# A change to a kernel

A Trainium2 kernel in raw Bass. Each change is traced through the code before it is run; then its result is given, and at the end why.

## The inputs

From the reference program:

~~~python
kernel_name = 'mk_rec_standalone_d1_rec_r8_585824'
_drawn_inputs = setup_inputs
def setup_inputs(seed: int=0):
    np.random.seed(seed)
    _w = jnp.asarray
    def _rec_inputs():
        import jax
        import jax.numpy as jnp
        _rk = jax.random.key(seed)
        r_x = -0.000154596 + 0.999967 * jax.random.normal(jax.random.fold_in(_rk, 1), (2048, 64, 128), jnp.float32)
        return r_x
    r_x = _rec_inputs()
    def _L0_rec_setup():
        import jax, jax.numpy as jnp
        import numpy as np
        B, F, E = (2048, 64, 128)
        ATT_D, HEADS = (32, 4)
        def _split_heads(t):
            b, f, _ = t.shape
            return t.reshape(b, f, HEADS, ATT_D).transpose(2, 0, 1, 3)
        key = jax.random.key(seed)
        k0, k1, k2, k3, k4 = jax.random.split(key, 5)
        return {'x': jax.random.normal(k0, (B, F, E), dtype=jnp.float32), 'W_query': jax.random.normal(k1, (E, ATT_D * HEADS), dtype=jnp.float32) * 0.05, 'W_key': jax.random.normal(k2, (E, ATT_D * HEADS), dtype=jnp.float32) * 0.05, 'W_value': jax.random.normal(k3, (E, ATT_D * HEADS), dtype=jnp.float32) * 0.05, 'W_res': jax.random.normal(k4, (E, ATT_D * HEADS), dtype=jnp.float32) * 0.05}
    _L0_rec_all = _L0_rec_setup()
    _L0_rec_in = {k: v for k, v in _L0_rec_all.items() if k in ('W_query', 'W_key', 'W_value', 'W_res')}
    del _L0_rec_all
    return {'r_x': r_x, 'L0_rec_W_query': _L0_rec_in['W_query'], 'L0_rec_W_key': _L0_rec_in['W_key'], 'L0_rec_W_value': _L0_rec_in['W_value'], 'L0_rec_W_res': _L0_rec_in['W_res']}
def setup_inputs(seed=0):
    import zlib
    import numpy as np
    out = dict(_drawn_inputs(seed))
    spreads = {}
    factors = {}
    for name, (base, spread) in spreads.items():
        noise = np.random.default_rng([zlib.crc32(name.encode()), seed]).standard_normal(out[name].shape)
        drawn = base * np.exp(spread * noise) if base else spread * noise
        out[name] = jnp.asarray(drawn.astype(out[name].dtype))
    for name, factor in factors.items():
        out[name] = (out[name] * factor).astype(out[name].dtype)
    return out
~~~

## The kernel

This version passes the check below.

~~~python
from contextlib import ExitStack
import concourse.bass as bass
from concourse import mybir
F32 = mybir.dt.float32
F32R = mybir.dt.float32r
ALU = mybir.AluOpType
ACT = mybir.ActivationFunctionType
AX_X = mybir.AxisListType.X
P = 128
HEADS = 4
D = 32
F = 64
BLK = 32
PAIRS = 2
SEQS = 2
TILES = 4
HALF = 2
BANK = 512
TOK = TILES * P
HTOK = HALF * P
VW = D + 1
O_AT = TILES * F
RING = 4
def attention_program(nc, x, w_query, w_key, w_value, w_res, out):
    B, _, E = x.shape
    COLS = HEADS * D
    assert E == P and COLS == P and x.shape[1] == F and F * SEQS == P
    N = B // (SEQS * TILES)
    assert N * SEQS * TILES == B and N % RING == 0 and N > 2 * RING
    x_blocks = x.rearrange("(n u s) (g t) (b i) -> n b t (u s g) i", u=TILES, s=SEQS, t=BLK, i=BLK)
    out_bodies = out.rearrange("(n u s) f e -> n (s f) u e", u=TILES, s=SEQS)
    with ExitStack() as ctx:
        def sb(name, shape, dt=F32):
            return ctx.enter_context(nc.sbuf_tensor(name, shape, dt))
        def banks(name, n=1):
            return ctx.enter_context(nc.psum_tensor(name, [P, n * BANK], F32))
        def sem(name):
            return ctx.enter_context(nc.semaphore(name))
        ident = sb("ident", [P, P])
        w_raw = sb("w_raw", [P, 4, COLS])
        w_hi = sb("w_hi", [P, 4, COLS], F32R)
        w_lo = sb("w_lo", [P, 4, COLS], F32R)
        x_in = sb("x_in", [P, 2, TOK])
        x_t = sb("x_t", [P, TOK])
        x_hi = [sb(f"x_hi{n}", [P, TOK], F32R) for n in range(RING)]
        x_lo = [sb(f"x_lo{n}", [P, TOK], F32R) for n in range(RING)]
        y = sb("y", [P, 2, TILES, COLS])
        qk = sb("qk", [P, 2, 2, HTOK])
        vr = [sb(f"vr{n}", [P, 2, 4, HALF, PAIRS, VW]) for n in range(RING)]
        v_diag = [sb(f"v_diag{n}", [P, SEQS, 2, HALF, PAIRS, 2, VW]) for n in range(2)]
        row_max = sb("row_max", [P, HEADS * TILES])
        shifted = sb("shifted", [P, TILES, HEADS, F])
        probs = sb("probs", [P, TILES, HEADS, F])
        probs_t = sb("probs_t", [P, 2, HALF * PAIRS, P])
        inv_sum = sb("inv_sum", [P, TILES, HEADS])
        attn = sb("attn", [P, 2, TILES, HEADS, D])
        ps_so = banks("ps_so", HEADS)
        ps_qk, ps_vr, ps_pt = banks("ps_qk"), banks("ps_vr"), banks("ps_pt")
        w_loaded = sem("w_loaded")
        x_loaded = [sem(f"x_loaded{n}") for n in range(2)]
        y_stored = [sem(f"y_stored{n}") for n in range(2)]
        ident_zero, ident_ready = sem("ident_zero"), sem("ident_ready")
        ones_ready, diag_zero = sem("ones_ready"), sem("diag_zero")
        whi_ready, wlo_ready = sem("whi_ready"), sem("wlo_ready")
        xt_done, xhi_ready, xlo_ready = sem("xt_done"), sem("xhi_ready"), sem("xlo_ready")
        s_done, max_ready, shifted_ready, probs_ready = sem("s_done"), sem("max_ready"), sem("shifted_ready"), sem("probs_ready")
        v_moved = sem("v_moved")
        o_done, inv_ready, attn_ready, y_ready = sem("o_done"), sem("inv_ready"), sem("attn_ready"), sem("y_ready")
        qk_done, qk_ready = sem("qk_done"), sem("qk_ready")
        vr_done, vr_ready = sem("vr_done"), sem("vr_ready")
        pt_done, pt_ready, sum_ready = sem("pt_done"), sem("pt_ready"), sem("sum_ready")
        block = ctx.enter_context(nc.Block())
        def run(step):
            for i in range(N + 3):
                step(i, i % RING)
        def run_looped(engine, step):
            for i in range(RING):
                step(i, i)
            with engine.Fori(1, N // RING - 1) as ring:
                for n in range(RING):
                    step(ring * RING + n, n)
            for i in range(N - RING, N + 2):
                step(i, i % RING)
        def has(i):
            return not isinstance(i, int) or 0 <= i < N
        def halves(i, a):
            return i * 2 + a + 1
        def dma_count(i, n, each):
            return (i - n % 2) * (8 * each) + 16 * each
        @block.sync
        def _(sp):
            def load(i, n):
                for b in range(E // BLK):
                    sp.dma_start(x_in[b * BLK:(b + 1) * BLK, n % 2].rearrange("t (c i) -> t c i", i=BLK),
                                 x_blocks[i, b]).then_inc(x_loaded[n % 2], 16)
            def step(i, n):
                if has(i + 4):
                    sp.wait_ge(xt_done, i + 3)
                    load(i + 4, n)
                if has(i - 3):
                    sp.wait_ge(y_ready, i - 2)
                    sp.dma_start(out_bodies[i - 3], y[:, (n + 1) % 2]).then_inc(y_stored[(n + 1) % 2], 16)
            for i in range(4):
                if i >= 2:
                    sp.wait_ge(xt_done, i - 1)
                load(i, i)
            run(step)
            for n in range(2):
                sp.wait_ge(y_stored[n], 8 * N)
        @block.gpsimd
        def _(pool):
            def step(i, n):
                if has(i - 2):
                    pool.wait_ge(attn_ready, i - 1)
                    if has(i - 4):
                        pool.wait_ge(y_stored[n % 2], dma_count(i - 4, n, 1))
                    for a in range(2):
                        nc.gpsimd.tensor_tensor(
                            y[:, n % 2, a * HALF:(a + 1) * HALF].rearrange("k t (p j d) -> k j (t p) d", j=2, d=D),
                            attn[:, n % 2, a * HALF:(a + 1) * HALF].rearrange("k t (p j) d -> k j (t p) d", j=2),
                            vr[(n + 2) % RING][:, a, 2:4, :, :, 0:D].rearrange("k j t p d -> k j (t p) d"),
                            ALU.add).then_inc(sum_ready, 1)
                if has(i):
                    pool.wait_ge(vr_ready, halves(i, 1))
                    if has(i - 2):
                        pool.wait_ge(o_done, i - 1)
                    if has(i - 2):
                        pool.wait_ge(sum_ready, halves(i - 2, 1))
                    for j in range(2):
                        for m, seq in enumerate((1 - j, j)):
                            nc.gpsimd.tensor_copy(
                                v_diag[n % 2][j * F:(j + 1) * F, seq, :, :, :, j].rearrange("k a t p d -> k a (t p) d"),
                                vr[n][seq * F:(seq + 1) * F, :, j].rearrange("k a t p d -> k a (t p) d"),
                            ).then_inc(v_moved, 1)
                            if m == 0 or j == 1:
                                pool.wait_ge(v_moved, i * 4 + j * 2 + m + 1)
            nc.gpsimd.memset(ident[:, :], 0.0).then_inc(ident_zero, 1)
            for n in range(RING):
                last = nc.gpsimd.memset(vr[n][:, :, :, :, :, :], 1.0)
            last.then_inc(ones_ready, 1)
            for n in range(2):
                last = nc.gpsimd.memset(v_diag[n][:, :, :, :, :, :, :], 0.0)
            last.then_inc(diag_zero, 1)
            pool.wait_ge(diag_zero, 1)
            pool.wait_ge(ident_zero, 1)
            nc.gpsimd.affine_select(out=ident[:, :], in_=ident[:, :], compare_op=ALU.not_equal, fill=1.0, base=0,
                                    pattern=[[-1, P]], channel_multiplier=1).then_inc(ident_ready, 1)
            run(step)
        @block.tensor
        def _(pe):
            def project_qk(i, n, a):
                pe.wait_ge(xlo_ready, i + 1)
                if a == 1 or has(i - 1):
                    pe.wait_ge(qk_ready, halves(i, a) - 1)
                tok = slice(a * HTOK, (a + 1) * HTOK)
                for w in range(2):
                    ps = ps_qk[:, w * HTOK:(w + 1) * HTOK]
                    nc.tensor.matmul(ps, w_hi[:, w, :], x_hi[n][:, tok], start=True, stop=False)
                    nc.tensor.matmul(ps, w_lo[:, w, :], x_hi[n][:, tok], start=False, stop=False)
                    last = nc.tensor.matmul(ps, w_hi[:, w, :], x_lo[n][:, tok], start=False, stop=True)
                last.then_inc(qk_done, 1)
            def project_vr(i, n, a):
                if a == 1 or has(i - 1):
                    pe.wait_ge(vr_ready, halves(i, a) - 1)
                w_vr_hi = w_hi[:, 2:4, :].rearrange("p w c -> p (w c)")
                w_vr_lo = w_lo[:, 2:4, :].rearrange("p w c -> p (w c)")
                for t in range(HALF):
                    ps = ps_vr[:, t * 2 * COLS:(t + 1) * 2 * COLS]
                    tok = slice((a * HALF + t) * P, (a * HALF + t + 1) * P)
                    nc.tensor.matmul(ps, x_hi[n][:, tok], w_vr_hi, start=True, stop=False)
                    nc.tensor.matmul(ps, x_hi[n][:, tok], w_vr_lo, start=False, stop=False)
                    last = nc.tensor.matmul(ps, x_lo[n][:, tok], w_vr_hi, start=False, stop=True)
                last.then_inc(vr_done, 1)
            def score(i, a):
                for u in range(a * HALF, (a + 1) * HALF):
                    for s in range(SEQS):
                        for h in range(HEADS):
                            b = u % HALF * SEQS + s
                            rows, at = slice(h * D, (h + 1) * D), h * BANK + u * F
                            last = nc.tensor.matmul(
                                ps_so[s * F:(s + 1) * F, at:at + F], qk[rows, a, 0, b * F:(b + 1) * F],
                                qk[rows, a, 1, b * F:(b + 1) * F], start=True, stop=True)
                return last
            def transpose_probs(i, a):
                if a == 1 or has(i - 1):
                    pe.wait_ge(pt_ready, halves(i, a) - 1)
                for t in range(HALF):
                    for p in range(PAIRS):
                        c, pair = t * PAIRS + p, probs[:, a * HALF + t, p * 2:p * 2 + 2, :].rearrange("q j f -> q (j f)")
                        last = nc.tensor.transpose(ps_pt[:, c * P:(c + 1) * P], pair, ident[:, :])
                last.then_inc(pt_done, 1)
            def weigh_values(i, n):
                for a in range(2):
                    for t in range(HALF):
                        for p in range(PAIRS):
                            for s in range(SEQS):
                                at = (a * HALF + t) * BANK + O_AT + p * 2 * VW
                                last = nc.tensor.matmul(
                                    ps_so[s * F:(s + 1) * F, at:at + 2 * VW],
                                    probs_t[:, a, t * PAIRS + p, s * F:(s + 1) * F],
                                    v_diag[n % 2][:, s, a, t, p].rearrange("k j d -> k (j d)"), start=True, stop=True)
                last.then_inc(o_done, 1)
            def step(i, n):
                if has(i):
                    if has(i - 1):
                        pe.wait_ge(shifted_ready, i)
                    if has(i - 3):
                        pe.wait_ge(attn_ready, i - 2)
                    pe.wait_ge(qk_ready, halves(i, 0))
                    score(i, 0)
                if has(i - 2):
                    pe.wait_ge(pt_ready, halves(i - 2, 1))
                    pe.wait_ge(v_moved, (i - 2) * 4 + 4)
                    if not has(i):
                        pe.wait_ge(shifted_ready, N)
                        pe.wait_ge(attn_ready, i - 2)
                    weigh_values(i - 2, n)
                if has(i):
                    pe.wait_ge(qk_ready, halves(i, 1))
                    score(i, 1).then_inc(s_done, 1)
                if has(i - 1):
                    pe.wait_ge(probs_ready, i)
                    transpose_probs(i - 1, 0)
                if has(i + 1):
                    project_qk(i + 1, (n + 1) % RING, 0)
                if has(i):
                    project_vr(i, n, 0)
                if has(i - 1):
                    transpose_probs(i - 1, 1)
                if has(i + 1):
                    project_qk(i + 1, (n + 1) % RING, 1)
                if has(i):
                    project_vr(i, n, 1)
            pe.wait_ge(ident_ready, 1)
            pe.wait_ge(wlo_ready, 1)
            project_qk(0, 0, 0)
            project_qk(0, 0, 1)
            run_looped(pe, step)
        @block.scalar
        def _(act):
            def copy_qk(i, a):
                act.wait_ge(qk_done, halves(i, a))
                if has(i - 1):
                    act.wait_ge(s_done, i)
                nc.scalar.copy(qk[:, a].rearrange("p w t -> p (w t)"), ps_qk[:, :]).then_inc(qk_ready, 1)
            def copy_vr(i, n, a):
                act.wait_ge(vr_done, halves(i, a))
                if has(i - 4):
                    act.wait_ge(v_moved, (i - 4) * 4 + 4)
                    act.wait_ge(sum_ready, halves(i - 4, a))
                nc.scalar.copy(
                    vr[n][:, a, :, :, :, 0:D],
                    ps_vr[:, :].rearrange("k (t j p d) -> k j t p d", t=HALF, j=4, p=PAIRS)).then_inc(vr_ready, 1)
            def clip(i, n):
                act.wait_ge(sum_ready, halves(i, 1))
                nc.scalar.activation(y[:, n].rearrange("k t c -> k (t c)"), y[:, n].rearrange("k t c -> k (t c)"),
                                     ACT.Relu).then_inc(y_ready, 1)
            def copy_pt(i, a):
                act.wait_ge(pt_done, halves(i, a))
                if has(i - 1):
                    act.wait_ge(o_done, i)
                nc.scalar.copy(probs_t[:, a].rearrange("p c q -> p (c q)"), ps_pt[:, :]).then_inc(pt_ready, 1)
            def step(i, n):
                if has(i - 3):
                    clip(i - 3, (n + 1) % 2)
                if has(i - 1):
                    copy_pt(i - 1, 0)
                if has(i + 1):
                    copy_qk(i + 1, 0)
                if has(i):
                    copy_vr(i, n, 0)
                if has(i - 1):
                    copy_pt(i - 1, 1)
                if has(i + 1):
                    copy_qk(i + 1, 1)
                if has(i):
                    act.wait_ge(shifted_ready, i + 1)
                    if has(i - 1):
                        act.wait_ge(pt_done, halves(i - 1, 1))
                    nc.scalar.activation(probs[:, :].rearrange("q u h f -> q (u h f)"),
                                         shifted[:, :].rearrange("q u h f -> q (u h f)"),
                                         ACT.Exp).then_inc(probs_ready, 1)
                    copy_vr(i, n, 1)
            for w, weight in enumerate((w_query, w_key)):
                act.dma_start(w_raw[:, w, :], weight).then_inc(w_loaded, 16)
            for w, weight in ((2, w_value), (3, w_res)):
                for j in range(2):
                    act.dma_start(w_raw[:, w, j * F:(j + 1) * F].rearrange("e (p d) -> e p d", p=PAIRS),
                                  weight.rearrange("e (p j d) -> e j p d", p=PAIRS, j=2)[:, j]).then_inc(w_loaded, 16)
            act.wait_ge(w_loaded, 96)
            nc.scalar.copy(w_hi[:, :, :], w_raw[:, :, :]).then_inc(whi_ready, 1)
            act.wait_ge(ones_ready, 1)
            copy_qk(0, 0)
            copy_qk(0, 1)
            run(step)
        @block.vector
        def _(dve):
            def split_x(i, n):
                dve.wait_ge(x_loaded[n % 2], dma_count(i, n, 4))
                if has(i - 1):
                    dve.wait_ge(xlo_ready, i)
                nc.vector.transpose(x_t[:, :], x_in[:, n % 2]).then_inc(xt_done, 1)
                dve.wait_ge(xt_done, i + 1)
                if has(i - 4):
                    dve.wait_ge(vr_done, halves(i - 4, 1))
                nc.vector.tensor_copy(x_hi[n][:, :], x_t[:, :]).then_inc(xhi_ready, 1)
                dve.wait_ge(xhi_ready, i + 1)
                nc.vector.tensor_tensor(x_lo[n][:, :], x_t[:, :], x_hi[n][:, :].bitcast(F32),
                                        ALU.subtract).then_inc(xlo_ready, 1)
            def step(i, n):
                bank = ps_so[:, :].rearrange("q (h c) -> q h c", h=HEADS)
                scores = bank[:, :, 0:O_AT].rearrange("q h (u f) -> q h u f", f=F)
                heads = bank[:, :, O_AT:O_AT + HEADS * VW].rearrange("q u (h d) -> q u h d", d=VW)
                if has(i):
                    dve.wait_ge(s_done, i + 1)
                    nc.vector.reduce_max(row_max[:, :].rearrange("q (h u) -> q h u", h=HEADS), scores,
                                         AX_X).then_inc(max_ready, 1)
                    dve.wait_ge(max_ready, i + 1)
                    if has(i - 1):
                        dve.wait_ge(probs_ready, i)
                    nc.vector.tensor_tensor(shifted[:, :].rearrange("q u h f -> q h u f"), scores,
                                            row_max[:, :].rearrange("q (h u) -> q h u", h=HEADS).unsqueeze(3)
                                            .to_broadcast([P, HEADS, TILES, F]),
                                            ALU.subtract).then_inc(shifted_ready, 1)
                if has(i - 2):
                    dve.wait_ge(o_done, i - 1)
                    nc.vector.reciprocal(inv_sum[:, :, :], heads[:, :, :, D]).then_inc(inv_ready, 1)
                    dve.wait_ge(inv_ready, i - 1)
                    if has(i - 4):
                        dve.wait_ge(sum_ready, halves(i - 4, 1))
                    nc.vector.tensor_tensor(
                        attn[:, n % 2], heads[:, :, :, 0:D],
                        inv_sum[:, :, :].unsqueeze(3).to_broadcast([P, TILES, HEADS, D]),
                        ALU.mult).then_inc(attn_ready, 1)
                if has(i + 2):
                    split_x(i + 2, (n + 2) % RING)
            dve.wait_ge(whi_ready, 1)
            nc.vector.tensor_tensor(w_lo[:, :, :], w_raw[:, :, :], w_hi[:, :, :].bitcast(F32),
                                    ALU.subtract).then_inc(wlo_ready, 1)
            split_x(0, 0)
            split_x(1, 1)
            run(step)
_INS = ["r_x", "L0_rec_W_query", "L0_rec_W_key", "L0_rec_W_value", "L0_rec_W_res"]
def kernel(**inputs):
    import numpy as _np
    import concourse.bacc as _bacc
    from concourse import mybir as _mybir
    from concourse.bass_utils import run_bass_kernel_spmd as _run
    nc = _bacc.Bacc("TRN2", target_bir_lowering=False, num_devices=1)
    arrays, args = {}, []
    for name in _INS:
        a = _np.ascontiguousarray(inputs[name])
        arrays[f"in_{name}_dram"] = a
        args.append(nc.dram_tensor(f"in_{name}_dram", a.shape, _mybir.dt.from_np(a.dtype), kind="ExternalInput").ap())
    shape = inputs["r_x"].shape
    out = nc.dram_tensor("out_0_dram", shape, _mybir.dt.float32, kind="ExternalOutput").ap()
    attention_program(nc, *args, out)
    r = _run(nc, [arrays], core_ids=[0])
    return r.results[0]["out_0_dram"]
~~~

## The check

Each version is built for the chip and then run in the instruction-level simulator with its race detector on. The run must end, and the outputs must be finite and agree with the reference within bounds. A version can fail by a data race, a semaphore race, a deadlock, NaN or inf, wrong values, a read of memory that it has not written, or a refusal by the build. The simulator fills memory that was never written with NaN and refuses most reads of bytes that still belong to an earlier tile.

## Change 1, to the kernel above

~~~diff
--- before.py
+++ after.py
@@ -206,8 +206,9 @@
                         pe.wait_ge(shifted_ready, i)
                     if has(i - 3):
                         pe.wait_ge(attn_ready, i - 2)
-                    pe.wait_ge(qk_ready, halves(i, 0))
+                    pe.wait_ge(qk_ready, halves(i, 1))
                     score(i, 0)
+                    score(i, 1).then_inc(s_done, 1)
                 if has(i - 2):
                     pe.wait_ge(pt_ready, halves(i - 2, 1))
                     pe.wait_ge(v_moved, (i - 2) * 4 + 4)
@@ -215,9 +216,6 @@
                         pe.wait_ge(shifted_ready, N)
                         pe.wait_ge(attn_ready, i - 2)
                     weigh_values(i - 2, n)
-                if has(i):
-                    pe.wait_ge(qk_ready, halves(i, 1))
-                    score(i, 1).then_inc(s_done, 1)
                 if has(i - 1):
                     pe.wait_ge(probs_ready, i)
                     transpose_probs(i - 1, 0)
~~~

### Trace

1. The diff.
 - Hunk 1, PE `step`: the wait before `score(i, 0)` rises from `halves(i, 0)` = 2i+1 to `halves(i, 1)` = 2i+2. `score(i, 1).then_inc(s_done, 1)` now follows at once. It touches `qk[:, 1]`, `ps_so` columns 0..255 of all four banks, `qk_ready` and `s_done`.
 - Hunk 2: the old wait and `score(i, 1)` after `weigh_values(i - 2, n)` are removed. That call writes `ps_so` from column `O_AT` = 256.

2. Can the raised wait form a cycle? `qk_ready` 2i+2 comes from `copy_qk(i, 1)` in ACT step i-1. Ahead of it on ACT stand `clip(i-4)`, `copy_pt(i-2, ·)`, `copy_qk(i, 0)` and `copy_vr(i-1, 0)`. Their inputs are `pt_done`, `qk_done` and `vr_done` from PE step i-1, `o_done` i-2 from `weigh_values(i-3)` in PE step i-1, and `s_done` = i from step i-1. For i=0, two prologue `copy_qk` calls give 2. For i=2 the wait is 6, met from PE step 1. A middle trip, i=500, waits for 1002, from PE step 499. For i=N-1 it waits for 2N, from step N-2. Nothing requires PE step i itself, so the cycle does not exist.

3. Does the earlier second score read valid `qk`? `copy_qk(i, 1)` is the second increment of the pair, and ACT is a strict FIFO queue, so 2i+2 covers both halves. The next overwrite, `copy_qk(i+1, a)`, waits for `s_done` i+1, carried by the last score matmul. The Trainium skill (TensorE page) states that matmuls start and complete in program order, so every read of `qk` by both scores precedes it.

4. Are the score columns free? `pe.wait_ge(shifted_ready, i)` precedes both calls, and the subtract of trip i-1 is the last reader of the old scores. `attn_ready` i-2 covers the attention reads of trip i-3 in the same banks. Both waits stand before the moved call.

5. What did `s_done` promise before? The old order was `score(i,0)`, `weigh_values(i-2)`, `score(i,1)` with the increment. In-order completion meant that `s_done` = i+1 also proved `weigh_values(i-2)` finished. Now the increment fires with `weigh_values(i-2)` still to be issued.

6. Who relied on that? DVE does `dve.wait_ge(s_done, i + 1)`, then `reduce_max` over `scores = bank[:, :, 0:O_AT]`, all 128 partitions and banks h=0..3; then, after `max_ready`, the subtract reads the same area. `weigh_values` uses `at = (a * HALF + t) * BANK + O_AT + p * 2 * VW`: a,t give banks 0..3, columns 256..387, rows 0..63 and 64..127. The bytes are disjoint, but bank and quadrants are the same.

7. By trips: at i=0 and i=1 `has(i-2)` is false, so there is no overlap. At i=2 PE issues both scores, `s_done` reaches 3, then PE waits `pt_ready` 2 and `v_moved` 4 and issues `weigh_values(0)` into banks 0..3. DVE in step 2 needs only `s_done` 3 before reading banks 0..3. Does any PE wait hold `weigh_values(0)` behind that read? `pt_ready` = 2 comes from ACT `copy_pt(0, 1)` and `v_moved` = 4 from the pool's trip 0; neither needs `shifted_ready` 3. `shifted_ready` N is waited only under `if not has(i)`, so not here. Does DVE wait for `o_done` first? Only after the subtract, in its `has(i - 2)` part. Nothing orders the two. A middle trip, i=500, has the same pattern: `s_done` 501 releases the reads of trip 500 beside `weigh_values(498)`. The last scored trip, i=N-1, repeats it; i=N and N+1 are protected by the printed `shifted_ready` wait.

8. Do disjoint columns save it? The Trainium skill (PSUM page) says that a TensorE write and a VectorE read in one bank and quadrant collide even at disjoint columns; the hardware does not arbitrate, and readers mostly get wrong data. The tail guard `pe.wait_ge(shifted_ready, N)` separates exactly this pair where no score follows.

9. Remaining consumers of the earlier `s_done`: ACT's Exp waits `shifted_ready` and `pt_done`, so `probs` is safe. `copy_pt(i-1, ·)` still waits `o_done` i, which guards `probs_t`; the pool's `v_diag` writes wait `o_done` too. Semaphore increments stay one per trip from one engine each.

10. Weighing: no cycle, no unwritten read, no new operand form. The unordered PE write beside DVE reads in the four `ps_so` banks starts at i=2 and recurs each trip through N-1. The forecast is a PSUM bank conflict reported as a data race; wrong values would only be its consequence.

Verdict before the run: it fails with a data race (chance of passing: 7 in 100).

### Result

The version failed with a data race.

~~~text
PsumBankConflict: PSUM bank conflict (core 0): DVE READ(ps_so) and the earlier PE WRITE(ps_so) both use PSUM bank 0, partitions 0-31, and nothing orders them: the earlier instruction is PE instruction #167 and engine DVE is only synchronized with PE instructions through #164.
Prior Instruction I-5629 :  PE Matmult out=[dt.float32@ps_so_set+322:[[2048, 64], [1, 66]]] in=[dt.float32@v_diag0_set+66:[[1056, 128], [1, 66]], dt.float32@probs_t_set+128:[[1024, 128], [1, 64]]] start_tensor_calc=True stop_tensor_calc=True tile_size=(128, 64) tile_position=(0, 0) 
Current Instruction I-13073 : DVE TensorReduce wait:S[s_done]>=3 out=[dt.float32@row_max_set:[[16, 128], [1, 16]]] in=[dt.float32@ps_so_set:[[2048, 128], [512, 4], [64, 4], [1, 64]]] op=AluOpType.max axis=AxisListType.X  update:S[max_ready]++1
~~~

## Trying a fix

Step 7 found this fault. `s_done` >= 3 releases trip 2's `reduce_max` over `ps_so`, while PE #167, at +322 = `O_AT` + 2 * 33, is `weigh_values(0)` with a=t=s=0, p=1. DVE's knowledge ends at PE #164, likely the last score matmul. PE must wait for `shifted_ready` i+1 before weighing.

~~~diff
--- before.py
+++ after.py
@@ -216,4 +216,6 @@
                         pe.wait_ge(shifted_ready, N)
                         pe.wait_ge(attn_ready, i - 2)
+                    else:
+                        pe.wait_ge(shifted_ready, i + 1)
                     weigh_values(i - 2, n)
                 if has(i - 1):
~~~

The subtract follows `reduce_max` through `max_ready`, so `shifted_ready` i+1 puts both score reads before weighing. The new risk is a cycle: that subtract needs `s_done` i+1, already issued, and `probs_ready` i, whose Exp in ACT step i-1 needs `pt_done` 2i-2 from PE step i-1. DVE step i-1 needs `o_done` i-2, also from PE step i-1. No producer needs `weigh_values(i - 2, n)`, so a pass is very likely. Chance of passing: 95 in 100.

The patched version passed the check.

The run confirms that the wait for `shifted_ready` i+1 orders the pair and that the build and run end without deadlock; the patched version was not run on a chip. The patch cures the fault and keeps both scores together. It gives up weighing beside DVE's reads of the new scores, an overlap that was the fault itself. The last two trips already had their wait, so no other place needs mending.

## Why change 1 failed

The deciding rule, from the message and the Trainium skill's PSUM page, is that two engines need ordering per bank and quadrant, not per address. Before the change, `weigh_values(i - 2, n)` stood ahead of the incrementing matmul, so in-order completion put its writes before DVE's reads. A chip would be harmed if the accesses overlap: the page gives a `PSUM_COLLISION` error and mostly wrong reads (not run).

The trace in hindsight. The forecast was right. Steps 5 to 8 decided it, and the message bears them out.

Step 9 is false in "still waits `o_done` i": `copy_pt(i-1, ·)` waits `o_done` i-1, which already covers `weigh_values(i-2)`, so its closure holds. Step 9's "one per trip" is also false: `qk_ready` rises twice per trip and `v_moved` four times; `s_done` does rise once. Step 1 pairs `qk[:, 1]` with "columns 0..255"; `score(i, 1)` writes 128..255, and `score(i, 0)` writes 0..127.

Step 2 leaves out the `sum_ready` and `v_moved` waits on ACT, though these look back to earlier trips and its conclusion stands; the patched version ran to its end. Steps 2 and 7 take i=500 as a middle trip, but N = 2048 / 8 = 256, so the scored trips end at 255 and that trip does not exist; trip 128, which waits for `qk_ready` 258, shows the same pattern.

To carry over. When a matmul that carries a semaphore increment is moved ahead of other matmuls, list what that increment used to prove finished, and compare those PSUM writes with every access that it releases on another engine, read or write, by bank and quadrant, not by column.
